# Context accumulation: high-half probabilities against both key halves in one matmul, with a two-step low-half evacuation

A Trainium2 kernel in raw Bass, reviewed for correctness before it was run.

## The reference

~~~python
import numpy as np
import jax
import jax.numpy as jnp
def _softmax(x, axis=-1):
    return jax.nn.softmax(x, axis=axis)
def _gelu(x):
    return jax.nn.gelu(x, approximate=True)
def _silu(x):
    return jax.nn.silu(x)
def _sigmoid(x):
    return jax.nn.sigmoid(x)
def _layernorm(x, axis=-1, eps=1e-05):
    m = jnp.mean(x, axis=axis, keepdims=True)
    v = jnp.var(x, axis=axis, keepdims=True)
    return (x - m) / jnp.sqrt(v + eps)
def _scatter_add(tgt, idx, src, axis=0):
    return tgt.at[idx].add(src)
def _segment_sum(src, seg, n):
    return jax.ops.segment_sum(src, seg, n)
kernel_name = 'mk_perceiver_d1_seqx_r4_8da7d9'
def setup_inputs(seed: int=0):
    np.random.seed(seed)
    _w = jnp.asarray
    def _rec_inputs():
        import jax
        import jax.numpy as jnp
        _rk = jax.random.key(seed)
        x = -0.0002928 + 1 * jax.random.normal(jax.random.fold_in(_rk, 1), (2, 256, 512), jnp.float32)
        _lenS = 256 - jax.random.randint(jax.random.fold_in(_rk, 7), (2,), 0, max(1, 256 // 4) + 1, jnp.int32)
        _lenS2 = 4096 - jax.random.randint(jax.random.fold_in(_rk, 8), (2,), 0, max(1, 4096 // 4) + 1, jnp.int32)
        _ctx_512P = jax.random.normal(jax.random.fold_in(_rk, 11), (2, 16, 128), jnp.float32)
        _ctx_512c = jax.random.dirichlet(jax.random.fold_in(_rk, 511), 0.3 * jnp.ones((16,), jnp.float32), (2, 4096))
        _ctx_512t = jnp.einsum('bsk,bkd->bsd', _ctx_512c, _ctx_512P)
        _ctx_512t = _ctx_512t * jax.lax.rsqrt(jnp.mean(jnp.square(_ctx_512t)) + 1e-12) * 0.953939
        ctx_512 = 0.000227908 + 0.99994 * (_ctx_512t + 0.3 * jax.random.normal(jax.random.fold_in(_rk, 611), (2, 4096, 128), jnp.float32))
        return (x, ctx_512)
    x, ctx_512 = _rec_inputs()
    def _L0_xattn_setup():
        import jax, jax.numpy as jnp
        import numpy as np
        B, S, L = (2, 256, 256)
        DIM_Q, H, K, D_C, D_CQ, R = (512, 16, 128, 128, 384, 64)
        def _rope_tables(length, dim):
            inv = 1.0 / 10000.0 ** (jnp.arange(0, dim, 2, dtype=jnp.float32) / dim)
            f = jnp.arange(length, dtype=jnp.float32)[:, None] * inv[None, :]
            sin = jnp.repeat(jnp.sin(f), 2, axis=-1)
            cos = jnp.repeat(jnp.cos(f), 2, axis=-1)
            return (sin, cos)
        def _rotate_half(x):
            half = x.shape[-1] // 2
            return jnp.concatenate([-x[..., half:], x[..., :half]], axis=-1)
        def _apply_rope(x, sin, cos):
            return x * cos + _rotate_half(x) * sin
        key = jax.random.key(seed)
        ks = jax.random.split(key, 8)
        return {'hidden_q': jax.random.normal(ks[0], (B, S, DIM_Q), jnp.float32), 'kv_c': jax.random.normal(ks[1], (B, L, D_C), jnp.float32), 'Wq': jax.random.normal(ks[2], (H * K, DIM_Q), jnp.float32) / np.sqrt(DIM_Q).astype(np.float32), 'w_kc_q': jax.random.normal(ks[3], (H, K, D_CQ), jnp.float32) / np.sqrt(K).astype(np.float32), 'w_kc_kv': jax.random.normal(ks[4], (H, K, D_C), jnp.float32) / np.sqrt(K).astype(np.float32), 'W_qr': jax.random.normal(ks[5], (H, D_CQ, R), jnp.float32) / np.float32(np.sqrt(D_CQ) * np.sqrt(R)), 'W_kr': jax.random.normal(ks[6], (H, D_C, R), jnp.float32) / np.sqrt(D_C).astype(np.float32), 'Wo': jax.random.normal(ks[7], (DIM_Q, H * K), jnp.float32) / np.sqrt(H * K).astype(np.float32)}
    _L0_xattn_all = _L0_xattn_setup()
    _L0_xattn_in = {k: v for k, v in _L0_xattn_all.items() if k in ('Wq', 'w_kc_q', 'w_kc_kv', 'W_qr', 'W_kr', 'Wo')}
    del _L0_xattn_all
    def _L0_attn_setup():
        import jax, jax.numpy as jnp
        import numpy as np
        B, N, D = (4, 1024, 512)
        H = 16
        KH = 16
        DK = D // H
        key = jax.random.key(seed)
        kx, kq, kk, kv, ko = jax.random.split(key, 5)
        s = 1.0 / np.sqrt(D).astype(np.float32)
        return {'x': jax.random.normal(kx, (B, N, D), jnp.float32), 'Wq': jax.random.normal(kq, (D, D), jnp.float32) * s, 'Wk': jax.random.normal(kk, (D, D), jnp.float32) * s, 'Wv': jax.random.normal(kv, (D, D), jnp.float32) * s, 'Wo': jax.random.normal(ko, (D, D), jnp.float32) * s}
    _L0_attn_all = _L0_attn_setup()
    _L0_attn_in = {k: v for k, v in _L0_attn_all.items() if k in ('Wq', 'Wk', 'Wv', 'Wo')}
    del _L0_attn_all
    def _L0_ffn_setup():
        import jax, jax.numpy as jnp
        import numpy as np
        DIM = 512
        HID = 1408
        ZERO_POINT = 128.0
        def _qlinear(x, wq, scale):
            W = (wq.astype(jnp.float32) - ZERO_POINT) * scale[:, None]
            return jnp.einsum('bsd,hd->bsh', x, W)
        key = jax.random.key(seed)
        ks = jax.random.split(key, 7)
        B, S = (4, 512)
        sg = jax.random.uniform(ks[1], (HID,)) * (0.02 / np.sqrt(DIM)) + 0.0001
        su = jax.random.uniform(ks[3], (HID,)) * (0.02 / np.sqrt(DIM)) + 0.0001
        sd = jax.random.uniform(ks[5], (DIM,)) * (0.02 / np.sqrt(HID)) + 0.0001
        return {'x': jax.random.normal(ks[0], (B, S, DIM), dtype=jnp.float32), 'wq_gate': jax.random.randint(ks[2], (HID, DIM), 0, 64, dtype=jnp.int32), 's_gate': sg, 'wq_up': jax.random.randint(ks[4], (HID, DIM), 0, 64, dtype=jnp.int32), 's_up': su, 'wq_down': jax.random.randint(ks[6], (DIM, HID), 0, 64, dtype=jnp.int32), 's_down': sd}
    _L0_ffn_all = _L0_ffn_setup()
    _L0_ffn_in = {k: v for k, v in _L0_ffn_all.items() if k in ('wq_gate', 's_gate', 'wq_up', 's_up', 'wq_down', 's_down')}
    del _L0_ffn_all
    return {'x': x, 'ctx_512': ctx_512, 'L0_xattn_Wq': _L0_xattn_in['Wq'], 'L0_xattn_w_kc_q': _L0_xattn_in['w_kc_q'], 'L0_xattn_w_kc_kv': _L0_xattn_in['w_kc_kv'], 'L0_xattn_W_qr': _L0_xattn_in['W_qr'], 'L0_xattn_W_kr': _L0_xattn_in['W_kr'], 'L0_xattn_Wo': _L0_xattn_in['Wo'], 'L0_attn_Wq': _L0_attn_in['Wq'], 'L0_attn_Wk': _L0_attn_in['Wk'], 'L0_attn_Wv': _L0_attn_in['Wv'], 'L0_attn_Wo': _L0_attn_in['Wo'], 'L0_ffn_wq_gate': _L0_ffn_in['wq_gate'], 'L0_ffn_s_gate': _L0_ffn_in['s_gate'], 'L0_ffn_wq_up': _L0_ffn_in['wq_up'], 'L0_ffn_s_up': _L0_ffn_in['s_up'], 'L0_ffn_wq_down': _L0_ffn_in['wq_down'], 'L0_ffn_s_down': _L0_ffn_in['s_down']}
def reference(x, ctx_512, L0_xattn_Wq, L0_xattn_w_kc_q, L0_xattn_w_kc_kv, L0_xattn_W_qr, L0_xattn_W_kr, L0_xattn_Wo, L0_attn_Wq, L0_attn_Wk, L0_attn_Wv, L0_attn_Wo, L0_ffn_wq_gate, L0_ffn_s_gate, L0_ffn_wq_up, L0_ffn_s_up, L0_ffn_wq_down, L0_ffn_s_down):
    import jax
    import jax.numpy as jnp
    def _L0_xattn_ref(hidden_q, kv_c, Wq, w_kc_q, w_kc_kv, W_qr, W_kr, Wo):
        import jax, jax.numpy as jnp
        import numpy as np
        B, S, L = (2, 256, 256)
        DIM_Q, H, K, D_C, D_CQ, R = (512, 16, 128, 128, 384, 64)
        def _rope_tables(length, dim):
            inv = 1.0 / 10000.0 ** (jnp.arange(0, dim, 2, dtype=jnp.float32) / dim)
            f = jnp.arange(length, dtype=jnp.float32)[:, None] * inv[None, :]
            sin = jnp.repeat(jnp.sin(f), 2, axis=-1)
            cos = jnp.repeat(jnp.cos(f), 2, axis=-1)
            return (sin, cos)
        def _rotate_half(x):
            half = x.shape[-1] // 2
            return jnp.concatenate([-x[..., half:], x[..., :half]], axis=-1)
        def _apply_rope(x, sin, cos):
            return x * cos + _rotate_half(x) * sin
        Bv, Sv, _ = hidden_q.shape
        _, Lv, _ = kv_c.shape
        q_hk = (hidden_q @ Wq.T).reshape(Bv, Sv, H, K)
        q_big = jnp.einsum('bshk,hkq->bshq', q_hk, w_kc_q)
        sin_q, cos_q = _rope_tables(Sv, D_CQ)
        q_big = _apply_rope(q_big, sin_q[None, :, None, :], cos_q[None, :, None, :])
        sin_k, cos_k = _rope_tables(Lv, D_C)
        kv_r = _apply_rope(kv_c, sin_k[None], cos_k[None])
        q_r = jnp.einsum('bshq,hqr->bhsr', q_big, W_qr)
        k_r = jnp.einsum('bld,hdr->bhlr', kv_r, W_kr)
        scores = jnp.einsum('bhsr,bhlr->bhsl', q_r, k_r)
        attn = jax.nn.softmax(scores, axis=-1)
        ctx_c = jnp.einsum('bhsl,bld->bhsd', attn, kv_r)
        ctx_lat = jnp.einsum('bhsd,hkd->bhsk', ctx_c, w_kc_kv)
        ctx = ctx_lat.transpose(0, 2, 1, 3).reshape(Bv, Sv, H * K)
        return ctx @ Wo.T
    def _L0_attn_ref(x, Wq, Wk, Wv, Wo):
        import jax, jax.numpy as jnp
        import numpy as np
        B, N, D = (4, 1024, 512)
        H = 16
        KH = 16
        DK = D // H
        b, n, d = x.shape
        q = (x @ Wq).reshape(b, n, H, DK)
        k = (x @ Wk).reshape(b, n, KH, DK)
        v = (x @ Wv).reshape(b, n, KH, DK)
        scores = jnp.einsum('bnhd,bnkd->bnhk', q, k)
        o = jnp.einsum('bnhk,bnkd->bnhd', scores, v)
        return o.reshape(b, n, d) @ Wo
    def _L0_ffn_ref(x, wq_gate, s_gate, wq_up, s_up, wq_down, s_down):
        import jax, jax.numpy as jnp
        import numpy as np
        DIM = 512
        HID = 1408
        ZERO_POINT = 128.0
        def _qlinear(x, wq, scale):
            W = (wq.astype(jnp.float32) - ZERO_POINT) * scale[:, None]
            return jnp.einsum('bsd,hd->bsh', x, W)
        gate = _qlinear(x, wq_gate, s_gate)
        gate = jax.nn.silu(gate)
        up = _qlinear(x, wq_up, s_up)
        return _qlinear(gate * up, wq_down, s_down)
    x = x + _L0_xattn_ref(_layernorm(x, axis=-1), ctx_512, L0_xattn_Wq, L0_xattn_w_kc_q, L0_xattn_w_kc_kv, L0_xattn_W_qr, L0_xattn_W_kr, L0_xattn_Wo)
    x = x + _L0_attn_ref(_layernorm(x, axis=-1), L0_attn_Wq, L0_attn_Wk, L0_attn_Wv, L0_attn_Wo)
    x = x + _L0_ffn_ref(_layernorm(x, axis=-1), L0_ffn_wq_gate, L0_ffn_s_gate, L0_ffn_wq_up, L0_ffn_s_up, L0_ffn_wq_down, L0_ffn_s_down)
    return x
_drawn_inputs = setup_inputs
def setup_inputs(seed=0):
    import zlib
    import numpy as np
    out = dict(_drawn_inputs(seed))
    spreads = {}
    factors = {'L0_ffn_s_gate': 8.0, 'L0_ffn_s_up': 8.0, 'L0_ffn_s_down': 8.0}
    for name, (base, spread) in spreads.items():
        noise = np.random.default_rng([zlib.crc32(name.encode()), seed]).standard_normal(out[name].shape)
        drawn = base * np.exp(spread * noise) if base else spread * noise
        out[name] = jnp.asarray(drawn.astype(out[name].dtype))
    for name, factor in factors.items():
        out[name] = (out[name] * factor).astype(out[name].dtype)
    return out
~~~

## The kernel before

This version passed the check below.

Parts that the change does not touch are left out, as marked.

~~~python
from contextlib import ExitStack
import numpy as np
import concourse.bass as bass
from concourse import mybir
F32 = mybir.dt.float32
F32R = mybir.dt.float32r
F16 = mybir.dt.float16
BF16 = mybir.dt.bfloat16
I32 = mybir.dt.int32
ALU = mybir.AluOpType
ACT = mybir.ActivationFunctionType
AX_X = mybir.AxisListType.X
P = 128
B, S, D = 2, 256, 512
NT = B * S // P
DC = D // P
H = 16
L = 4096
DCQ, R = 384, 64
QC = DCQ // P
CHUNK = 1024
NCH = L // CHUNK
HALF = 512
LB = L // P
TPH = S // P
NSTEP = NCH * TPH
PIECE = 512
NP = L // PIECE
HID = 1408
HC = HID // P
DK = D // H
NG = P // 8
EPS = 1e-5
ZERO_POINT = 128.0
PSCALE = 2.0 ** 14
EXP_BITS = 0x7F800000
EXP_ONE = 1 << 23
AHEAD = 9
FIRST = 5
KEPT = 6
DRAIN = 8
SPLIT_FROM, SPLIT_EVERY = 7, 8
EARLY_SIZES = 4
SPLITS = NP + H
RING = 3
TURNED = 4
SOON = 12
WO_COL = 1 + 2 * H
ROPE_TURNS = (1, 0, 2)
ROPE_STEPS = 9
NQT = B * H * TPH
def build(nc, x, ctx_kv, wq_t, w_kcq, w_qr, w_kr, w_kckv, wo_t, cos_q, sin_q, cos_k, sin_k,
          w_mix, w_gu, w_dn, s_gu, s_dn, out):
    with ExitStack() as stack:
        def sem(name):
            return stack.enter_context(nc.semaphore(name))
        def sb(st, name, shape, dt=F32):
            return st.enter_context(nc.sbuf_tensor(name, shape, dt))
        ps_s = stack.enter_context(nc.psum_tensor("ps_s", [P, 4, HALF], F32))
        ps_t = stack.enter_context(nc.psum_tensor("ps_t", [P, 2, HALF], F32))
        ps_o = stack.enter_context(nc.psum_tensor("ps_o", [P, 2, HALF], F32))
# ... lines 62 to 87 left out
        with ExitStack() as keys:
# ... lines 89 to 94 left out
            bound = sb(keys, "bound", [P, WO_COL + 1])
            power = sb(keys, "power", [P, 4, WO_COL + 1], I32)
            kscale = power[:, 2, 0:1].bitcast(F32)
            kunscale = power[:, 3, 0:1].bitcast(F32)
            wscale = power[:, 2, WO_COL:WO_COL + 1].bitcast(F32)
            wunscale = power[:, 3, WO_COL:WO_COL + 1].bitcast(F32)
            unscale = sb(keys, "unscale", [P, H])
            against = sb(keys, "against", [P, H])
            with ExitStack() as once:
                x_in1 = sb(once, "x_in1", [P, NT, D])
            with ExitStack() as st:
                xnT_hi = sb(st, "xnT_hi", [P, DC, B * S], F32R)
                xnT_lo = sb(st, "xnT_lo", [P, DC, B * S], F32R)
            kt1 = sb(keys, "kt1", [P, NP, 2, PIECE], F16)
            with ExitStack() as st:
                cs_k = sb(st, "cs_k", [P, 2, 2, PIECE])
                krot = sb(st, "krot", [P, B, PIECE])
                with ExitStack() as once:
                    wq_s = sb(once, "wq_s", [P, 2, DC, P])
                wq_lo = sb(st, "wq_lo", [P, 2, DC, P], F32R)
                wq_hi = sb(st, "wq_hi", [P, 2, DC, P], F32R)
                wkcq_s = sb(st, "wkcq_s", [P, 2, DCQ])
                wkckv_s = sb(st, "wkckv_s", [P, 2, P])
                wot_s = sb(st, "wot_s", [P, 2, D])
                cosq = sb(st, "cosq", [P, QC, S])
                sinq = sb(st, "sinq", [P, QC, S])
                qhk = sb(st, "qhk", [P, 2, B * S])
                qrot = sb(st, "qrot", [P, 2, QC, B * S])
                wqr_s = sb(st, "wqr_s", [P, 2, 2, QC, R])
                wkr_s = sb(st, "wkr_s", [P, 2, P])
                qr_s = sb(st, "qr_s", [P, B * S])
                q_size = sb(st, "q_size", [P, B * S], BF16)
                qcos = sb(st, "qcos", [P, 3, QC, B * S])
                xn = qcos[:, :, :, :].rearrange("p i c s -> p (i c s)")[:, 0:NT * D]\
                    .rearrange("p (t d) -> p t d", d=D)
            with ExitStack() as st:
                nmax = sb(st, "nmax", [P, 2, NCH])
                nrow = sb(st, "nrow", [P, 2, 1])
                rsum = sb(st, "rsum", [P, 2, NCH])
                pair_sum = sb(st, "pair_sum", [P, 2])
                lsum = sb(st, "lsum", [P, 2, 1])
                lrec = sb(st, "lrec", [P, 2, 1])
                q_raw = sb(st, "q_raw", [P, P])
                q_hi = sb(st, "q_hi", [P, 3, P], F16)
                q_lo = sb(st, "q_lo", [P, 3, P], F16)
                whole = sb(st, "whole", [P, 40])
                prob = sb(st, "prob", [P, 2, CHUNK])
                sized = sb(st, "sized", [P, KEPT, CHUNK])
                p_both = sb(st, "p_both", [P, RING, 2, CHUNK], F16)
                c_both = sb(st, "c_both", [P, 2, TPH, 2, P], F16)
                pt_both = sb(st, "pt_both", [P, TURNED, 2, CHUNK // P, P], F16)
                a_size = sb(st, "a_size", [P, B * S], BF16)
        xres = sb(stack, "xres", [P, NT, D])
        late = sb(stack, "late", [P, H, P])
        with ExitStack() as st:
            wdn_raw = sb(st, "wdn_raw", [P, HC, D], I32)
        with ExitStack() as st:
            wdn = sb(st, "wdn", [P, HC, D], F32R)
            yn = sb(st, "yn", [P, 2, D])
            nT_hi = sb(st, "nT_hi", [P, DC, TPH, P], F32R)
            nT_lo = sb(st, "nT_lo", [P, DC, TPH, P], F32R)
            wmix_hi = sb(st, "wmix_hi", [P, 3 * DC * D], F32R)
            qT = sb(st, "qT", [P, NG, P])
            kT = sb(st, "kT", [P, NG, P])
            vT = sb(st, "vT", [P, NG, P])
            vtok = sb(st, "vtok", [P, TPH, NG, DK])
            same = sb(st, "same", [P, TPH, 4, P])
            gact = late[:, 0:4, :].rearrange("p (i a) s -> p i (a s)", i=2)
            hid = late[:, 4:8, :].rearrange("p (i a) s -> p i (a s)", i=2)
            dsc = late[:, 8:12, :].rearrange("p a s -> p (a s)")
            sdn = late[:, 12:16, :].rearrange("p a s -> p (a s)")
            sgu = sb(st, "sgu", [P, HC, 2])
            mixT = sb(st, "mixT", [P, 2 * DC, P])
        kt = (kt0, kt1)
        wmix = kvr[:, :, :].rearrange("p b c -> p (b c)")
        hT_hi, hT_lo = hT[:, 0, :], hT[:, 1, :]
        x_in = [sem(f"x_in{i}") for i in range(2)]
        x_again = [sem(f"x_again{t}") for t in range(NT)]
        tab_in = sem("tab_in")
        cs_in = [sem(f"cs_in{i}") for i in range(2)]
        wq_in = [sem(f"wq_in{i}") for i in range(2)]
        wkcq_in = [sem(f"wkcq_in{i}") for i in range(2)]
        wrest_in = [sem(f"wrest_in{i}") for i in range(2)]
        wqr_in = [sem(f"wqr_in{i}") for i in range(2)]
        const_ok = sem("const_ok")
        st_ln = sem("st_ln")
        var_ok = sem("var_ok")
        rstd_ok = sem("rstd_ok")
        nmr_ok = sem("nmr_ok")
# ... lines 184 to 186 left out
        xnT_ok = sem("xnT_ok")
        wqh_ok = sem("wqh_ok")
        wq_ok = sem("wq_ok")
        a_done = sem("a_done")
        b_done = sem("b_done")
        r_done = sem("r_done")
        d_done = sem("d_done")
        c_done = sem("c_done")
        qhk_ok = sem("qhk_ok")
        qr_ok = sem("qr_ok")
        d_ok = sem("d_ok")
        qabs_ok = sem("qabs_ok")
        rope = sem("rope")
        kmax_ok = sem("kmax_ok")
        qsum_ok = sem("qsum_ok")
        wsum_ok = sem("wsum_ok")
        bound_mm = sem("bound_mm")
        bound_ok = sem("bound_ok")
        power_ok = sem("power_ok")
        krope = sem("krope")
        kt_in = [sem(f"kt_in{c}") for c in range(NCH)]
        kt_next = sem("kt_next")
        knh_done = sem("knh_done")
        kn_done = sem("kn_done")
        s_done = sem("s_done")
        m_done = sem("m_done")
        exp_done = sem("exp_done")
        pt_in = [sem(f"pt_in{i}") for i in range(TURNED)]
        hi_done = sem("hi_done")
        lo_done = sem("lo_done")
        pv_done = sem("pv_done")
        nrow_done = sem("nrow_done")
        pair_ok = sem("pair_ok")
        lsum_ok = sem("lsum_ok")
        lrec_ok = sem("lrec_ok")
        ctx_half = sem("ctx_half")
        ctx_done = sem("ctx_done")
        ctx_in = [sem(f"ctx_in{i}") for i in range(2)]
        split_raw = sem("split_raw")
        split_half = sem("split_half")
        wo_done = sem("wo_done")
        qh_done = sem("qh_done")
        q_scaled = sem("q_scaled")
        q_ready = sem("q_ready")
        wmix_in = [sem(f"wmix_in{m}") for m in range(4)]
        wdn_in = sem("wdn_in")
        wgu_in = [sem(f"wgu_in{j}") for j in range(HC)]
        full = sem("full")
        out_full = sem("out_full")
        out_free = sem("out_free")
        wmixh_ok = sem("wmixh_ok")
        wmixl_ok = sem("wmixl_ok")
        vh_ok = sem("vh_ok")
        act_free = sem("act_free")
        dve_free = sem("dve_free")
        res_ok = sem("res_ok")
        part_ok = sem("part_ok")
        yn_ok = sem("yn_ok")
        period_ok = sem("period_ok")
        mask_mm = sem("mask_mm")
        mask_ok = sem("mask_ok")
        wdn_ok = sem("wdn_ok")
        wgu_ok = sem("wgu_ok")
        gact_ok = sem("gact_ok")
        nh_ok = sem("nh_ok")
        hid_ok = sem("hid_ok")
        hh_ok = sem("hh_ok")
        h_ok = sem("h_ok")
        dsc_ok = sem("dsc_ok")
        y_ok = sem("y_ok")
        y_out = sem("y_out")
        block = stack.enter_context(nc.Block())
        x_v = x.rearrange("b (u p) d -> p (b u) d", p=P)
# ... lines 260 to 268 left out
        def split_place(k):
            if k < NP:
                return kvr[:, 1, k * PIECE:(k + 1) * PIECE], kn[:, 1, k, 0, :], kn[:, 1, k, 1, :], kscale
            h = k - NP
            return wo_abs[:, h * D:(h + 1) * D], wo16[:, h, 0, :], wo16[:, h, 1, :], wscale
# ... lines 274 to 293 left out
        KN_DONE = B * NP
        NCHUNK = NQT * NCH
        T0 = 4 * H
        @block.sync
        def _(sp):
# ... lines 299 to 355 left out
            def turn_keys(b, p, done):
                sp.wait_ge(kn_done, b * NP + p + 1)
                sp.dma_start(kt[b][:, p].rearrange("d a (c l) -> d (a c) l", l=P),
                             kn[:, b, p].rearrange("l a k -> l (a k)"), transpose=True).then_inc(done, 16)
            for p in range(NP):
                turn_keys(0, p, kt_in[p // 2])
            def turn_contexts(p):
                sp.wait_ge(ctx_done, 2 * (p + 1))
                sp.dma_start(ctx16[:, 2 * p:2 * p + 2].rearrange("d t a q -> d (t a) q"),
                             c_both[:, p % 2].rearrange("q t a d -> q (t a d)"), transpose=True)\
# ... lines 366 to 397 left out
        def _(pool):
# ... lines 399 to 410 left out
            def inverse_root(t0, n, done):
                pool.wait_ge(var_ok, done)
                nc.gpsimd.tensor_tensor(rstd[:, t0:t0 + n], mv[:, t0:t0 + n, 1], mhalf[:, 0:n],
                                        ALU.pow).then_inc(rstd_ok, 1)
            def norm_root(norm):
                k, t = NORMS.index(norm), norm[1]
                inverse_root(t, 1, 2 + k)
                pool.wait_ge(rstd_ok, 2 + k)
                nc.gpsimd.tensor_scalar(nmr[:, t:t + 1], mv[:, t, 0:1], rstd[:, t:t + 1], -1.0,
                                        ALU.mult, ALU.mult).then_inc(nmr_ok, 1)
            inverse_root(0, NT, 1)
            def kv_rope(p, i, k):
# ... lines 423 to 427 left out
                for a in range(2):
                    nc.gpsimd.tensor_tensor(rot[:, :, :, a, :], halves[:, :, :, 1 - a, :],
                                            sn[:, :, a, :].unsqueeze(1).to_broadcast([P, B, PIECE // P, P // 2]),
                                            ALU.mult).then_inc(krope, 1)
                pool.drain()
                nc.gpsimd.tensor_tensor(kv, kv, cs_k[:, i, 0, :].unsqueeze(1).to_broadcast([P, B, PIECE]),
                                        ALU.mult).then_inc(krope, 1)
                pool.drain()
                nc.gpsimd.tensor_tensor(kv, kv, krot[:, :, :], ALU.add).then_inc(krope, 1)
                pool.drain()
            with pool.Fori(0, NP // 2) as pair:
                kv_rope(2 * pair, 0, pair + 1)
                kv_rope(2 * pair + 1, 1, pair + 1)
            def split_keys(p):
                cols = slice(p * PIECE, (p + 1) * PIECE)
                nc.gpsimd.tensor_tensor(kn_raw[:, :], kvr[:, 0, cols], kscale.to_broadcast([P, PIECE]),
                                        ALU.mult).then_inc(knh_done, 1)
                pool.drain()
                nc.gpsimd.tensor_copy(kn[:, 0, p, 0, :], kn_raw[:, :]).then_inc(knh_done, 1)
                pool.drain()
                nc.gpsimd.tensor_tensor(kn[:, 0, p, 1, :], kn_raw[:, :], kn[:, 0, p, 0, :],
                                        ALU.subtract).then_inc(kn_done, 1)
                pool.drain()
            def split_query(t):
                i, h = t % 3, t // TPH % H
                nc.gpsimd.tensor_tensor(q_raw[:, :], qctx[:, t * P:(t + 1) * P],
                                        power[:, 2, 1 + h:2 + h].bitcast(F32).to_broadcast([P, P]),
                                        ALU.mult).then_inc(q_scaled, 1)
                pool.drain()
                if t >= 3:
                    pool.wait_ge(s_done, NCH * (t - 2))
                nc.gpsimd.tensor_copy(q_hi[:, i, :], q_raw[:, :]).then_inc(qh_done, 1)
                pool.drain()
                nc.gpsimd.tensor_tensor(q_lo[:, i, :], q_raw[:, :], q_hi[:, i, :], ALU.subtract).then_inc(q_ready, 1)
                pool.drain()
            def row_sum(t):
                i = t % 2
                pool.wait_ge(exp_done, NCH * (t + 1))
                nc.gpsimd.tensor_tensor(pair_sum[:, :], rsum[:, i, 0:2], rsum[:, i, 2:4], ALU.add).then_inc(pair_ok, 1)
                pool.wait_ge(pair_ok, t + 1)
                nc.gpsimd.tensor_scalar(lsum[:, i, :], pair_sum[:, 0:1], pair_sum[:, 1:2], PSCALE, ALU.add,
                                        ALU.mult).then_inc(lsum_ok, 1)
                pool.wait_ge(lsum_ok, t + 1)
                if t >= 2:
                    pool.wait_ge(ctx_done, t - 1)
                nc.gpsimd.tensor_tensor(lrec[:, i, :], lsum[:, i, :], minus[:, :], ALU.pow).then_inc(lrec_ok, 1)
            pool.wait_ge(power_ok, 4)
            pool.wait_ge(mask_mm, 1)
# ... lines 476 to 492 left out
        def _(act):
            act.dma_start(x_in1[:, 2:4, :], x_v[:, 2:4, :]).then_inc(x_in[1], 16)
            act.wait_ge(mask_mm, 1)
            nc.scalar.copy(mask[:, :], ps_o[:, 0, 0:P]).then_inc(mask_ok, 1)
            def round_wq(i, k):
                act.wait_ge(wq_in[i], 16 * k)
# ... lines 499 to 502 left out
            def take_d(h):
                act.wait_ge(d_done, h + 1)
                nc.scalar.copy(wo_abs[:, h * D:(h + 1) * D], ps_o[:, 1, :]).then_inc(d_ok, 1)
            def take_qr(p):
                act.wait_ge(r_done, p + 1)
                nc.scalar.copy(qr_s[:, :], ps_o[:, 0, :] if p == H // 2 - 1 else ps_t[:, 1, :]).then_inc(qr_ok, 1)
            def take_qabs(p):
                act.wait_ge(c_done, 2 * p + 2)
# ... lines 511 to 596 left out
            def take_context(t):
# ... lines 598 to 602 left out
                nc.scalar.mul(c_both[:, p % 2, t % TPH, 0, :], ps_o[:, t % 2, 0:P],
                              lrec[:, t % 2, :]).then_inc(ctx_half, 1)
            for n in range(NCHUNK):
                exponents(n)
# ... lines 607 to 625 left out
            take_context(NQT - 1)
            def normalise(norm):
                k, t = NORMS.index(norm), norm[1]
                act.wait_ge(nmr_ok, k + 1)
# ... lines 630 to 655 left out
            def mixed(t, j):
# ... lines 657 to 659 left out
                last.then_inc(act_free, 1)
            def norm_columns(norm):
                t = norm[1]
                act.wait_ge(full, FULL[norm])
                nc.scalar.copy(nT_hi[:, :, t % 2, :],
                               bank(norm).rearrange("p (c s) -> p c s", c=DC)).then_inc(nh_ok, 1)
            def shift_gu(j):
                n = 2 * DC * P
# ... lines 668 to 744 left out
        def _(dve):
# ... lines 746 to 751 left out
            dve.wait_ge(st_ln, 2 * NT)
            nc.vector.tensor_scalar(mv[:, :, 1], mv[:, :, 1], EPS, None, ALU.add).then_inc(var_ok, 1)
            def wq_low(h, i):
                dve.wait_ge(wqh_ok, h + 1)
                nc.vector.tensor_tensor(wq_lo[:, i, :, :], wq_s[:, i, :, :], wq_hi[:, i, :, :].bitcast(F32),
                                        ALU.subtract).then_inc(wq_ok, 1)
            wq_low(0, 0)
            dve.wait_ge(rstd_ok, 1)
            for t in range(NT):
                nc.vector.tensor_scalar(xn[:, t, :], x_in1[:, t, :], mv[:, t, 0:1], rstd[:, t:t + 1],
                                        ALU.subtract, ALU.mult).then_inc(xn_ok, 1)
            def q_rope(h):
                q = ps_s[:, 0:QC, :].rearrange("p c (b s) -> p c b s", b=B)
# ... lines 765 to 773 left out
                def by_cosine(c):
                    nc.vector.tensor_tensor(q[:, c], q[:, c], cosq[:, c, :].unsqueeze(1).to_broadcast([P, B, S]),
                                            ALU.mult).then_inc(rope, 1)
                def add(c):
                    nc.vector.tensor_tensor(o[:, c], q[:, c], r[:, c], ALU.add).then_inc(rope, 1)
                dve.wait_ge(b_done, QC * h + 1)
                by_sine(1, whole, whole).then_inc(rope, 1)
# ... lines 781 to 802 left out
            for c in range(DC):
                dve.wait_ge(xnTh_ok, c + 1)
                nc.vector.tensor_tensor(xnT_lo[:, c, :], ps_s[:, c, :], xnT_hi[:, c, :].bitcast(F32),
                                        ALU.subtract).then_inc(xnT_ok, 1)
            wq_low(1, 1)
            dve.wait_ge(tab_in, 32)
# ... lines 809 to 818 left out
            def powers(k, c0, c1, done):
# ... lines 820 to 823 left out
                nc.vector.tensor_scalar(power[:, 1, c0:c1], power[:, 0, c0:c1], float(15 * EXP_ONE), -1.0, ALU.max,
                                        ALU.mult).then_inc(power_ok, 1)
                dve.wait_ge(power_ok, done + 2)
                nc.vector.tensor_scalar(power[:, 2, c0:c1], power[:, 1, c0:c1], float(268 * EXP_ONE), None,
                                        ALU.add).then_inc(power_ok, 1)
                nc.vector.tensor_scalar(power[:, 3, c0:c1], power[:, 1, c0:c1], -1.0, -float(14 * EXP_ONE), ALU.mult,
                                        ALU.add).then_inc(power_ok, 1)
            def back_to_scores(k, c0, c1, last, done):
                powers(k, c0, last, done)
                dve.wait_ge(power_ok, done + 4)
                heads = slice(c0 - 1, c1 - 1)
                nc.vector.tensor_scalar(unscale[:, heads], power[:, 3, c0:c1].bitcast(F32), kunscale, None,
                                        ALU.mult).then_inc(power_ok, 1)
                dve.wait_ge(power_ok, done + 5)
                nc.vector.tensor_scalar(against[:, heads], unscale[:, heads], -1.0, None, ALU.mult).then_inc(power_ok, 1)
            def largest_weights():
                dve.wait_ge(bound_ok, 3)
                nc.vector.tensor_reduce(bound[:, WO_COL:WO_COL + 1], bound[:, 1 + H:WO_COL], AX_X,
                                        ALU.max).then_inc(power_ok, 1)
                dve.wait_ge(power_ok, 4 + 6 + 1)
            powers(0, 0, 1, 0)
            for h in range(NP + 4, H):
                wq_low(h, h % 2)
                q_rope(h - 1)
            back_to_scores(1, 1, 1 + SOON, 1 + SOON, 4)
            q_rope(H - 1)
            def take_lo(n):
                dve.wait_ge(hi_done, n + 1)
                nc.vector.scalar_tensor_tensor(out=p_lo(n), in0=prob[:, n % 2, :], scalar=PSCALE,
                                               in1=p_hi(n), op0=ALU.mult, op1=ALU.subtract).then_inc(lo_done, 1)
            def chunk_maximum(n):
                dve.wait_ge(s_done, n + 1)
                i, c = n // NCH % 2, n % NCH
                if c == 0 and n >= 2 * NCH:
                    dve.wait_ge(nrow_done, n // NCH - 1)
                h = head_of(n)
                if n >= KEPT:
                    dve.wait_ge(exp_done, n - KEPT + 1)
                nc.vector.tensor_scalar(sized[:, n % KEPT, :], flat(slot(n)), against[:, h:h + 1], None, ALU.mult,
                                        ALU.min, accum_out=nmax[:, i, c:c + 1]).then_inc(m_done, 1)
            def row_maximum(t):
                dve.wait_ge(m_done, NCH * (t + 1))
                if t >= 2:
                    dve.wait_ge(exp_done, NCH * (t - 1))
                nc.vector.tensor_reduce(nrow[:, t % 2, :], nmax[:, t % 2, :], AX_X, ALU.min).then_inc(nrow_done, 1)
            def low_half(k):
                dve.wait_ge(split_half, k + 1)
                _, hi, lo, _ = split_place(k)
                nc.vector.tensor_tensor(lo, kn_raw[:, :], hi, ALU.subtract)\
                  .then_inc(kn_done if k < NP else wo_done, 1)
            def context_low(t):
                dve.wait_ge(ctx_half, t + 1)
                c = c_both[:, t // TPH % 2, t % TPH]
                nc.vector.scalar_tensor_tensor(out=c[:, 1, :], in0=ps_o[:, t % 2, 0:P], scalar=lrec[:, t % 2, :],
                                               in1=c[:, 0, :], op0=ALU.mult, op1=ALU.subtract).then_inc(ctx_done, 1)
            def layer_norm(norm):
                k = NORMS.index(norm)
                kind, t = norm
                if kind == "x":
                    dve.wait_ge(x_again[t], 16)
                    if t < 3:
                        dve.wait_ge(full, FULL["c", t])
                    else:
                        dve.wait_ge(out_full, 1)
                    nc.vector.scalar_tensor_tensor(out=xres[:, t, :], in0=out_bank(t), scalar=un_out[:, :],
                                                   in1=xres[:, t, :], op0=ALU.mult, op1=ALU.add).then_inc(out_free, 1)
                    dve.wait_ge(out_free, t + 1)
                else:
                    dve.wait_ge(full, FULL["mo", t])
                    nc.vector.tensor_tensor(xres[:, t, :], bank(("mo", t)), xres[:, t, :],
                                            ALU.add).then_inc(dve_free, 1)
                    dve.wait_ge(dve_free, FREE["mo", t])
                nc.vector.bn_stats(stats[:, t, :], xres[:, t, :]).then_inc(st_ln, 1)
                dve.wait_ge(st_ln, 2 * NT + 2 * k + 1)
                nc.vector.bn_aggr(mv[:, t, :], stats[:, t, :]).then_inc(st_ln, 1)
                dve.wait_ge(st_ln, 2 * NT + 2 * k + 2)
                nc.vector.tensor_scalar(mv[:, t, 1:2], mv[:, t, 1:2], EPS, None, ALU.add).then_inc(var_ok, 1)
            def look_ahead(n):
                chunk_maximum(n)
                if n % NCH == NCH - 1:
                    row_maximum(n // NCH)
            for n in range(FIRST):
                look_ahead(n)
            for n in range(NCHUNK):
                if n + FIRST < NCHUNK:
                    look_ahead(n + FIRST)
                if n % NCH == 1 and n >= 2 * NCH:
                    context_low(n // NCH - 2)
                take_lo(n)
                k = (n - SPLIT_FROM) // SPLIT_EVERY
                if 0 <= k < SPLITS and (n - SPLIT_FROM) % SPLIT_EVERY == 2:
                    low_half(k)
                if n == 4 * NCH + 2:
                    largest_weights()
                    back_to_scores(2, 1 + SOON, 1 + H, WO_COL + 1, 4 + 6 + 1)
                    nc.vector.tensor_scalar(un_out[:, :], wunscale, kunscale, None, ALU.mult).then_inc(power_ok, 1)
            context_low(NQT - 2)
            context_low(NQT - 1)
# ... lines 922 to 940 left out
            def mix_low(m):
                dve.wait_ge(wmixh_ok, m + 1)
                cols = slice(m * DC * D, (m + 1) * DC * D)
                nc.vector.tensor_tensor(wmix_lo[:, cols], wmix[:, cols], wmix_hi[:, cols].bitcast(F32),
                                        ALU.subtract).then_inc(wmixl_ok, 1)
            def same_token(t, j):
                dve.wait_ge(full, FULL["s", t, j])
                if j:
                    dve.wait_ge(full, FULL["o", t, j - 1])
                nc.vector.tensor_tensor(same[:, t % 2, :, :], bank(("s", t, j)).rearrange("p (g s) -> p g s", g=4),
                                        mask[:, :].unsqueeze(1).to_broadcast([P, 4, P]), ALU.mult).then_inc(dve_free, 1)
            def norm_low(norm):
                t = norm[1]
                dve.wait_ge(nh_ok, NORM_TURNS.index(norm) + 1)
                nc.vector.tensor_tensor(nT_lo[:, :, t % 2, :], bank(norm).rearrange("p (c s) -> p c s", c=DC),
                                        nT_hi[:, :, t % 2, :].bitcast(F32), ALU.subtract).then_inc(dve_free, 1)
            def gate_up(p, j):
                n = HC * p + j
# ... lines 959 to 961 left out
                nc.vector.scalar_tensor_tensor(out=hid[:, n % 2, :], in0=bank(("gu", p, j))[:, S:2 * S],
                                               scalar=sgu[:, j, 1:2], in1=gact[:, n % 2, :], op0=ALU.mult,
                                               op1=ALU.mult).then_inc(dve_free, 1)
            def hidden_low(p, j):
                n = HC * p + j
                dve.wait_ge(hh_ok, n + 1)
                cols = slice(j * S, (j + 1) * S)
                nc.vector.tensor_tensor(hT_lo[:, cols], hid[:, n % 2, :], hT_hi[:, cols].bitcast(F32),
                                        ALU.subtract).then_inc(h_ok, 1)
            def finish(t):
                dve.wait_ge(full, FULL["down", t])
                if t:
                    dve.wait_ge(y_ok, t)
                nc.vector.tensor_tensor(dsc, bank(("down", t)), sdn, ALU.mult).then_inc(dve_free, 1)
                dve.wait_ge(dve_free, FREE["down", t])
                nc.vector.tensor_tensor(xres[:, t, :], dsc, xres[:, t, :], ALU.add).then_inc(y_ok, 1)
            dve.wait_ge(mask_ok, 1)
            layer_norm(("x", 0))
# ... lines 980 to 1032 left out
        def _(pe):
            pe.wait_ge(const_ok, 5)
            pe.wait_ge(period_ok, 2)
            nc.tensor.matmul(ps_o[:, 0, 0:P], period, period, start=True, stop=True).then_inc(mask_mm, 1)
            def q_head(h, i, first=False):
                pe.wait_ge(wq_ok, h + 1)
                if not first:
# ... lines 1040 to 1047 left out
                last.then_inc(a_done, 1)
            def q_wide(h, i, k, first=False):
                pe.wait_ge(wkcq_in[i], 16 * k)
                pe.wait_ge(qhk_ok, h + 1)
# ... lines 1052 to 1106 left out
            for p in range(H // 2 - 1):
# ... lines 1108 to 1111 left out
                if p == 4:
                    pe.wait_ge(qabs_ok, 2 * p)
                    pe.wait_ge(kmax_ok, NP + 1)
                    add_up(ps_o[:, 0, 0:1], kmax[:, NP:NP + 1])
                if p == 6:
                    pe.wait_ge(qsum_ok, SOON)
                    add_up(ps_o[:, 0, 0:SOON], qsum[:, 0:SOON])
                q_wide(2 * p + 3, 1, p + 2)
                if 2 * p + 4 < H:
                    q_head(2 * p + 4, 0)
                value_weights(2 * p + 3)
                q_absorbed(p)
            def free_slot(k):
                if k >= RING:
                    pe.wait_ge(m_done, k - RING + 1)
                elif k == 0:
                    pe.wait_ge(qhk_ok, H)
                    pe.wait_ge(qr_ok, H // 2 - 1)
                else:
                    pe.wait_ge(rope, ROPE_STEPS * H)
                    pe.wait_ge(qabs_ok, H - 2)
            def scores(n):
                b, t, c = n // (NCHUNK // B), n // NCH, n % NCH
                free_slot(n)
                if c == 0:
                    pe.wait_ge(q_ready, t + 1)
                if t == 0:
                    pe.wait_ge(kt_in[c], 16 * 2)
                elif n == NCHUNK // B:
                    pe.wait_ge(kt_next, 16 * NP)
                for a in range(2):
                    o = slot(n)[:, a, :]
                    hi, lo = kt[b][:, 2 * c + a, 0, :], kt[b][:, 2 * c + a, 1, :]
                    nc.tensor.matmul(o, q_hi[:, t % 3, :], hi, start=True, stop=False)
                    nc.tensor.matmul(o, q_hi[:, t % 3, :], lo, start=False, stop=False)
                    last = nc.tensor.matmul(o, q_lo[:, t % 3, :], hi, start=False, stop=True)
                last.then_inc(s_done, 1)
            def weighed_keys(n):
                b, t, c = n // (NCHUNK // B), n // NCH, n % NCH
                if c == 0 and t >= 2:
                    pe.wait_ge(ctx_done, t - 1)
                if n < NCH:
                    pe.wait_ge(kn_done, 2 * (n + 1))
                elif n == NCHUNK // B:
                    pe.wait_ge(kn_done, KN_DONE)
                o = ps_o[:, t % 2, 0:P]
                pe.wait_ge(pt_in[n % TURNED], 16 * (n // TURNED + 1))
                pt_hi, pt_lo = pt_both[:, n % TURNED, 0], pt_both[:, n % TURNED, 1]
                per = PIECE // P
                for k in range(CHUNK // P):
                    p, keys = 2 * c + k // per, slice(k % per * P, (k % per + 1) * P)
                    nc.tensor.matmul(o, pt_hi[:, k, :], kn[:, b, p, 0, keys], start=(n % NCH + k == 0), stop=False)
                    nc.tensor.matmul(o, pt_hi[:, k, :], kn[:, b, p, 1, keys], start=False, stop=False)
                for k in range(CHUNK // P):
                    p, keys = 2 * c + k // per, slice(k % per * P, (k % per + 1) * P)
                    last = nc.tensor.matmul(o, pt_lo[:, k, :], kn[:, b, p, 0, keys], start=False,
                                            stop=(c == NCH - 1 and k == CHUNK // P - 1))
                last.then_inc(pv_done, 1)
            scores(0)
            scores(1)
            scores(2)
            scores(3)
            q_rotated(H // 2 - 1)
            scores(4)
            scores(5)
            q_absorbed(H // 2 - 1)
            for n in range(6, AHEAD):
                scores(n)
            pe.wait_ge(qabs_ok, H)
            def empty(item):
                k = TAIL.index(item)
                if k >= BANKS:
                    before = TAIL[k - BANKS]
                    if before[0] == "c":
                        pe.wait_ge(out_free, before[1] + 1)
                    elif before[0] in ACT_TAKES or before[:2] in ACT_TAKES:
                        pe.wait_ge(act_free, FREE[before])
                    else:
                        pe.wait_ge(dve_free, FREE[before])
                elif k == 6:
                    pe.wait_ge(ctx_done, NQT)
                else:
                    pe.wait_ge(m_done, NCHUNK)
                return bank(item)
            def context_head(t, h):
                if h == 0:
                    for i in range(2):
                        pe.wait_ge(ctx_in[i], 16 * (NQT // 8) * (t // TPH + 1))
                    if t < 3:
                        empty(("c", t))
                    else:
                        pe.wait_ge(ctx_done, NQT)
                    pe.wait_ge(wo_done, H)
                n = ctx_tile(t, h) // P
                o = out_bank(t)
                nc.tensor.matmul(o, ctx16[:, n, 0, :], wo16[:, h, 0, :], start=(h == 0), stop=False)
                nc.tensor.matmul(o, ctx16[:, n, 0, :], wo16[:, h, 1, :], start=False, stop=False)
                last = nc.tensor.matmul(o, ctx16[:, n, 1, :], wo16[:, h, 0, :], start=False, stop=(h == H - 1))
                if h == H - 1:
                    last.then_inc(full if t < 3 else out_full, 1)
            for n in range(NCHUNK):
                if n == 3 * NCH:
                    pe.wait_ge(ctx_done, 2)
                    pe.wait_ge(qsum_ok, H)
                    pe.wait_ge(wsum_ok, H)
# ... lines 1217 to 1371 left out
MIX_EARLY = _pair("s", 0, 0) + _pair("vt", 0)
# ... lines 1373 to 1375 left out
LATE = _pair("s", 1, 0) + _gate_up(0, 0, 1) + _pair("vt", 1) + _pair("s", 1, 1) + _gate_up(0, 1, 2)
# ... lines 1377 to 1379 left out
TAIL = ([("c", 0), ("c", 1), ("c", 2), ("x", 0), ("x", 1)] + _mix_in(0, "qkv")
        + MIX_EARLY + [("x", 2), ("mo", 0), ("x", 3), ("mo", 1)] + _mix_in(1, "qkv") + [("f", 0), ("f", 1)] + LATE
        + [("f", 2), ("f", 3), ("down", 0), ("down", 1)] + _gate_up(1, 0, HC) + [("down", 2), ("down", 3)])
BANKS = 7
EARLY_GU = 4
ACT_TAKES = ("q", "vt", ("o", 0), ("o", 2))
FULL = {item: k + 1 for k, item in enumerate(TAIL)}
FREE = {}
# ... lines 1388 to 1390 left out
NORMS = [("x", 0), ("x", 1), ("x", 2), ("x", 3), ("f", 0), ("f", 1), ("f", 2), ("f", 3)]
NORM_TURNS = NORMS
# ... lines 1393 to 1402 left out
def kernel(x, ctx_512, L0_xattn_Wq, L0_xattn_w_kc_q, L0_xattn_w_kc_kv, L0_xattn_W_qr, L0_xattn_W_kr,
# ... lines 1404 to 1442 left out
    for name, a in ins.items():
        a = np.ascontiguousarray(a)
        arrays[f"{name}_dram"] = a
        aps[name] = nc.dram_tensor(f"{name}_dram", list(a.shape), mybir.dt.from_np(a.dtype), kind="ExternalInput").ap()
    out = nc.dram_tensor("out_dram", [B, S, D], F32, kind="ExternalOutput").ap()
# ... lines 1448 to 1451 left out
~~~

## The change

The change merges the two matmuls that share `pt_hi` as stationary operand into one matmul whose moving operand covers the high and low key halves. The two products accumulate side by side in 256 columns of the context bank, while `pt_lo` times the high keys still adds to the first 128 columns. VectorE then joins the two sums when it forms the low fp16 half of the context, through a small fp32 scratch `c_rest` and a new semaphore `ctx_rest`. This halves the number of high-half matmul instructions and spares repeated weight loads.

~~~diff
--- before.py
+++ after.py
@@ -143,8 +143,9 @@
                 p_both = sb(st, "p_both", [P, RING, 2, CHUNK], F16)
                 c_both = sb(st, "c_both", [P, 2, TPH, 2, P], F16)
                 pt_both = sb(st, "pt_both", [P, TURNED, 2, CHUNK // P, P], F16)
                 a_size = sb(st, "a_size", [P, B * S], BF16)
+                c_rest = sb(st, "c_rest", [P, P])
         xres = sb(stack, "xres", [P, NT, D])
         late = sb(stack, "late", [P, H, P])
         with ExitStack() as st:
             wdn_raw = sb(st, "wdn_raw", [P, HC, D], I32)
@@ -219,8 +220,9 @@
         pair_ok = sem("pair_ok")
         lsum_ok = sem("lsum_ok")
         lrec_ok = sem("lrec_ok")
         ctx_half = sem("ctx_half")
+        ctx_rest = sem("ctx_rest")
         ctx_done = sem("ctx_done")
         ctx_in = [sem(f"ctx_in{i}") for i in range(2)]
         split_raw = sem("split_raw")
         split_half = sem("split_half")
@@ -872,11 +874,14 @@
                 nc.vector.tensor_tensor(lo, kn_raw[:, :], hi, ALU.subtract)\
                   .then_inc(kn_done if k < NP else wo_done, 1)
             def context_low(t):
                 dve.wait_ge(ctx_half, t + 1)
-                c = c_both[:, t // TPH % 2, t % TPH]
-                nc.vector.scalar_tensor_tensor(out=c[:, 1, :], in0=ps_o[:, t % 2, 0:P], scalar=lrec[:, t % 2, :],
-                                               in1=c[:, 0, :], op0=ALU.mult, op1=ALU.subtract).then_inc(ctx_done, 1)
+                c, norm = c_both[:, t // TPH % 2, t % TPH], lrec[:, t % 2, :]
+                nc.vector.scalar_tensor_tensor(out=c_rest[:, :], in0=ps_o[:, t % 2, P:2 * P], scalar=norm,
+                                               in1=c[:, 0, :], op0=ALU.mult, op1=ALU.subtract).then_inc(ctx_rest, 1)
+                dve.wait_ge(ctx_rest, t + 1)
+                nc.vector.scalar_tensor_tensor(out=c[:, 1, :], in0=ps_o[:, t % 2, 0:P], scalar=norm,
+                                               in1=c_rest[:, :], op0=ALU.mult, op1=ALU.add).then_inc(ctx_done, 1)
             def layer_norm(norm):
                 k = NORMS.index(norm)
                 kind, t = norm
                 if kind == "x":
@@ -1153,16 +1158,16 @@
                 if n < NCH:
                     pe.wait_ge(kn_done, 2 * (n + 1))
                 elif n == NCHUNK // B:
                     pe.wait_ge(kn_done, KN_DONE)
+                both = ps_o[:, t % 2, 0:2 * P].rearrange("q (a d) -> q a d", a=2)
                 o = ps_o[:, t % 2, 0:P]
                 pe.wait_ge(pt_in[n % TURNED], 16 * (n // TURNED + 1))
                 pt_hi, pt_lo = pt_both[:, n % TURNED, 0], pt_both[:, n % TURNED, 1]
                 per = PIECE // P
                 for k in range(CHUNK // P):
                     p, keys = 2 * c + k // per, slice(k % per * P, (k % per + 1) * P)
-                    nc.tensor.matmul(o, pt_hi[:, k, :], kn[:, b, p, 0, keys], start=(n % NCH + k == 0), stop=False)
-                    nc.tensor.matmul(o, pt_hi[:, k, :], kn[:, b, p, 1, keys], start=False, stop=False)
+                    nc.tensor.matmul(both, pt_hi[:, k, :], kn[:, b, p, :, keys], start=(n % NCH + k == 0), stop=False)
                 for k in range(CHUNK // P):
                     p, keys = 2 * c + k // per, slice(k % per * P, (k % per + 1) * P)
                     last = nc.tensor.matmul(o, pt_lo[:, k, :], kn[:, b, p, 0, keys], start=False,
                                             stop=(c == NCH - 1 and k == CHUNK // P - 1))
~~~

## The check

The check is the build for the chip, then a run in the instruction-level simulator with its race detector on. The run must end, and the outputs must be finite and agree with the reference within bounds. The ways it can end:

A. it passes
B. a data race: two accesses to the same memory (SBUF, PSUM or DRAM) that nothing orders, a PSUM bank conflict among them
C. a semaphore race: a wait that different increments can meet, or an increment or clear that is not ordered with a wait and can change what the wait sees
D. deadlock or hang: instructions wait on each other for ever, whether the build finds the cycle, the simulator stops, or the run times out
E. NaN or inf turns up in an output or on the way
F. wrong values: finite, but they differ from the reference by more than the check allows
G. a read of memory that was never written or still holds another tile's data, or an access out of bounds
H. the build refuses the kernel: no space, an operand or instruction that the hardware rules do not allow, or a check of the builder such as low-precision accumulation
I. the chip stops the program with an error

## The review, before the run

**Matmul shapes (safe).** `kn[:, b, p, :, keys]` is `[128, 2, 128]`, and `both` is columns 0:256 of one bank viewed as `[128, 2, 128]`. That is 256 fp32 columns, within one bank.

**Accumulation bits (safe).** The first matmul of a tile has `start=True` over both halves. Later matmuls accumulate, and `pt_lo` adds only to 0:128. One group at a time uses the bank. Columns 128:256 never see `stop=True`. The Trainium skill's PSUM page says that flag has no observable effect on hardware, so only a check of the build or the simulator could object.

**PSUM reuse (safe in shown code).** `ctx_done` now comes from the second DVE read. PE waits `ctx_done >= t-1` before tile t, so both reads of tile t-2 are finished. DVE's read of columns 128:256 follows `ctx_half`. ACT must have waited for the tile's last matmul first, and PE completes in order. Earlier full-bank uses (`take_d`, `take_qr`) already covered 0:512. The statistics matmuls around `n == 3 * NCH` are not shown. If they used bank 1 without a reader wait, they would collide, whatever the columns.

**Numerics (safe).** The result is `lo*norm - c_hi`, then `+ hi*norm`, both in fp32. The low sum is roughly 2^-11 of the high sum, so the residual still fits fp16.

**Space (safe).** The attention scope sums to about 66.8 KB per partition, and `c_rest` adds 512 bytes. The preceding query scope at the same base takes about 76.8 KB and fits. `c_rest` lands over `qcos`. Its first write comes after `chunk_maximum` has waited on scores that required `rope` to be complete. Tail buffers at that offset appear to be filled only after all contexts are done.

**RAW on `c_rest` (safe).** `dve.wait_ge(ctx_rest, t + 1)` stands between the write and the read.

**WAR on `c_rest` (least trusted).** There is one scratch buffer for all 64 tiles. The second instruction of `context_low(t-1)` reads it and increments `ctx_done` to t. The first instruction of `context_low(t)` overwrites it after waiting only for `ctx_half >= t+1`.

That wait does not imply `ctx_done >= t`. ACT's `take_context(t)` follows `lrec_ok`, whose Pool producer waits only `ctx_done >= t-1`. PE's wait is also `t-1`. Both leave tile t-1 unordered.

Inside the loop other waits help:
- After `context_low(t-1)` at `n = 4(t+1)+1`, the next trip runs a chunk maximum and then `row_maximum`. DVE there waits on its own later `m_done`, which implies the old read is complete.
- Tile 61 to tile 62 is probably covered by `lo_done` to `hi_done` through reuse of `prob`, though ACT's wait is not shown.

At the end nothing helps. `context_low(NQT - 2)` and `context_low(NQT - 1)` stand back to back with no instruction between them. `ctx_half = 64` can be reached without tile 62's second DVE instruction having finished. The write of `c_rest` for tile 63 against the read for tile 62 rests on program order alone.

Elsewhere this kernel does not rely on that order:
- `finish` waits `y_ok` before rewriting `dsc`, which only DVE writes and reads.
- `chunk_maximum` waits `nrow_done` before rewriting `nmax`.
- Pool drains after the last read of `q_raw`.

These waits suggest the detector wants same-engine reuse ordered by a semaphore. The missing line would be `if t: dve.wait_ge(ctx_done, t)`, or two alternating scratch slots. If the detector takes in-order issue as enough for write-after-read, the version passes.

**Semaphores and hangs (safe).** `ctx_rest` has one incrementer and one waiter on DVE, one increment per tile. `ctx_done` still gets exactly one increment per tile, so all its thresholds hold.

Chances: A 39, B 50, C 1, D 1, E 1, F 2, G 2, H 3, I 1.

Forecast: B

## The result

The version failed with a data race.

~~~text
RaceCondition: Single-core race (core 0)
WRITE(c_rest) without proper synchronization with prior op READ(c_rest) which is DVE instruction #946, but this WRITE is only synchronized with DVE instructions through #945.
Prior Instruction I-6899 : DVE TensorScalarPtr wait:S[ctx_rest]>=63 out=[dt.float16@c_both_set+640:[[1024, 128], [1, 128]]] in=[dt.float32@ps_o_set:[[1024, 128], [1, 128]], dt.float32@lrec_set:[[2, 128], [1, 1]], dt.float32@c_rest_set:[[128, 128], [1, 128]]] op0=AluOpType.mult reverse0=False op1=AluOpType.add reverse1=False apply_transpose=False is_tensor_scalar_addr=False is_scalar_tensor_tensor=True is_tensor_tensor_scan=False negate_second_output=False  update:S[ctx_done]++1
Current Instruction I-6901 : DVE TensorScalarPtr wait:S[ctx_half]>=64 out=[dt.float32@c_rest_set:[[128, 128], [1, 128]]] in=[dt.float32@ps_o_set+640:[[1024, 128], [1, 128]], dt.float32@lrec_set+1:[[2, 128], [1, 1]], dt.float16@c_both_set+768:[[1024, 128], [1, 128]]] op0=AluOpType.mult reverse0=False op1=AluOpType.subtract reverse1=False apply_transpose=False is_tensor_scalar_addr=False is_scalar_tensor_tensor=True is_tensor_tensor_scan=False negate_second_output=False  update:S[ctx_rest]++1
~~~

## The repair

A later version passed the same check. Against the failing version:

~~~diff
--- before.py
+++ after.py
@@ -138,19 +138,19 @@
                 q_hi = sb(st, "q_hi", [P, 3, P], F16)
                 q_lo = sb(st, "q_lo", [P, 3, P], F16)
                 whole = sb(st, "whole", [P, 40])
                 prob = sb(st, "prob", [P, 2, CHUNK])
                 sized = sb(st, "sized", [P, KEPT, CHUNK])
                 p_both = sb(st, "p_both", [P, RING, 2, CHUNK], F16)
                 c_both = sb(st, "c_both", [P, 2, TPH, 2, P], F16)
                 pt_both = sb(st, "pt_both", [P, TURNED, 2, CHUNK // P, P], F16)
                 a_size = sb(st, "a_size", [P, B * S], BF16)
-                c_rest = sb(st, "c_rest", [P, P])
+                c_rest = sb(st, "c_rest", [P, 2, P])
         xres = sb(stack, "xres", [P, NT, D])
         late = sb(stack, "late", [P, H, P])
         with ExitStack() as st:
             wdn_raw = sb(st, "wdn_raw", [P, HC, D], I32)
         with ExitStack() as st:
             wdn = sb(st, "wdn", [P, HC, D], F32R)
             yn = sb(st, "yn", [P, 2, D])
             nT_hi = sb(st, "nT_hi", [P, DC, TPH, P], F32R)
             nT_lo = sb(st, "nT_lo", [P, DC, TPH, P], F32R)
@@ -870,23 +870,23 @@
                 nc.vector.tensor_reduce(nrow[:, t % 2, :], nmax[:, t % 2, :], AX_X, ALU.min).then_inc(nrow_done, 1)
             def low_half(k):
                 dve.wait_ge(split_half, k + 1)
                 _, hi, lo, _ = split_place(k)
                 nc.vector.tensor_tensor(lo, kn_raw[:, :], hi, ALU.subtract)\
                   .then_inc(kn_done if k < NP else wo_done, 1)
             def context_low(t):
                 dve.wait_ge(ctx_half, t + 1)
                 c, norm = c_both[:, t // TPH % 2, t % TPH], lrec[:, t % 2, :]
-                nc.vector.scalar_tensor_tensor(out=c_rest[:, :], in0=ps_o[:, t % 2, P:2 * P], scalar=norm,
+                nc.vector.scalar_tensor_tensor(out=c_rest[:, t % 2, :], in0=ps_o[:, t % 2, P:2 * P], scalar=norm,
                                                in1=c[:, 0, :], op0=ALU.mult, op1=ALU.subtract).then_inc(ctx_rest, 1)
                 dve.wait_ge(ctx_rest, t + 1)
                 nc.vector.scalar_tensor_tensor(out=c[:, 1, :], in0=ps_o[:, t % 2, 0:P], scalar=norm,
-                                               in1=c_rest[:, :], op0=ALU.mult, op1=ALU.add).then_inc(ctx_done, 1)
+                                               in1=c_rest[:, t % 2, :], op0=ALU.mult, op1=ALU.add).then_inc(ctx_done, 1)
             def layer_norm(norm):
                 k = NORMS.index(norm)
                 kind, t = norm
                 if kind == "x":
                     dve.wait_ge(x_again[t], 16)
                     if t < 3:
                         dve.wait_ge(full, FULL["c", t])
                     else:
                         dve.wait_ge(out_full, 1)
~~~

## Which parts matter

Each of these was run through the same check:

- only the part of the repair at lines 147 to 147 (from `c_rest = sb(st, "c_rest", [P, P])`) of the failing version: was refused by the build ("AssertionError: scalar_tensor_tensor free size mismatch: AP[0] has 256 elements per partition, AP[1] has 128 elements per partition /   line 1453, in kernel: build(nc, out=out, **aps) /   line 746, in build: @block.vector")
- only the part of the repair at lines 879 to 879 (from `nc.vector.scalar_tensor_tensor(out=c_rest[:, :], in0=ps_o[:, t % 2, P:`) of the failing version: was refused by the build ("IndexError: too many indices for AP: access pattern is 2-dimensional, but 3 were indexed /   line 1453, in kernel: build(nc, out=out, **aps) /   line 746, in build: @block.vector")
- only the part of the repair at lines 883 to 883 (from `in1=c_rest[:, :], op0=ALU.mult, op1=ALU.add).then_inc(ctx_done, 1)`) of the failing version: was refused by the build ("IndexError: too many indices for AP: access pattern is 2-dimensional, but 3 were indexed /   line 1453, in kernel: build(nc, out=out, **aps) /   line 746, in build: @block.vector")
- the repair without its part at lines 147 to 147 (from `c_rest = sb(st, "c_rest", [P, P])`) of the failing version: was refused by the build ("IndexError: too many indices for AP: access pattern is 2-dimensional, but 3 were indexed /   line 1453, in kernel: build(nc, out=out, **aps) /   line 746, in build: @block.vector")
- the repair without its part at lines 879 to 879 (from `nc.vector.scalar_tensor_tensor(out=c_rest[:, :], in0=ps_o[:, t % 2, P:`) of the failing version: was refused by the build ("AssertionError: scalar_tensor_tensor free size mismatch: AP[0] has 256 elements per partition, AP[1] has 128 elements per partition /   line 1453, in kernel: build(nc, out=out, **aps) /   line 746, in build: @block.vector")
- the repair without its part at lines 883 to 883 (from `in1=c_rest[:, :], op0=ALU.mult, op1=ALU.add).then_inc(ctx_done, 1)`) of the failing version: was refused by the build ("AssertionError: scalar_tensor_tensor free size mismatch: AP[0] has 128 elements per partition, AP[2] has 256 elements per partition /   line 1453, in kernel: build(nc, out=out, **aps) /   line 746, in build: @block.vector")

## Why

The fault is a single fp32 scratch buffer, `c_rest = sb(st, "c_rest", [P, P])`, reused by every tile. No wait in `context_low` asks that the previous tile has finished reading it.

In `context_low(t)` the first DVE instruction writes `c_rest[:, :]`. After `dve.wait_ge(ctx_rest, t + 1)` the second reads it and increments `ctx_done`. The next write waits only on `dve.wait_ge(ctx_half, t + 1)`.

The tool's operands name the trips:
- The prior instruction waits `ctx_rest>=63`, so t = 62. Its output `c_both_set+640` is 512 for `62 // 2 % 2 = 1`, plus 0, plus 128 for the low half.
- The current instruction waits `ctx_half>=64`, so t = 63. Its input `ps_o_set+640` is bank 1 (512) plus column 128.

These are the two calls `context_low(NQT - 2)` and `context_low(NQT - 1)`, which stand back to back after the loop.

The wait `ctx_rest>=63` orders DVE behind tile 62's first instruction, which by code order is the natural reading of #945. Tile 62's second instruction is #946. Its completion is announced by `ctx_done` reaching 63, and tile 63's write does not depend on that. PE and Pool ask for `ctx_done` of `t-1` for tile t, which is 62 here. That covers tile 61's read and leaves tile 62's open. The detector does not accept DVE issue order as ordering the read before the write.

Earlier trips escape because of work between the calls. For tiles 0 to 60 the in-loop call sits at n = 4(t+2)+1. The following trip still has look-ahead work, a chunk maximum followed by `row_maximum(t + 3)`. That waits for an `m_done` increment from a DVE instruction issued after the read. Tile 61 is called at n = 253, with no look-ahead left, so any ordering against tile 62 has to come from another wait. The `prob` hand-over between ACT and `take_lo` is the likely one, but its ACT side is among the lines left out. The tool reported the 62/63 pair and not that one.

The repair gives `c_rest` two slots, indexed by `t % 2`. Tile 63's write now lands apart from tile 62's read. The slot was last read by tile t-2, and `ctx_done >= t-1` stands upstream of the tile's first matmul and of `lrec`. Both feed the ACT copy that raises `ctx_half`. So reuse is ordered by existing semaphores, and the repair cures the race.

All three changed lines belong to one change. Every partial run was refused by the build for a shape or indexing mismatch. Those runs show the lines must go together but say nothing about the race on their own. The merged matmul and the 256-column accumulation are untouched by the repair and pass with it.

A smaller repair would add `if t: dve.wait_ge(ctx_done, t)` before the first instruction (not run).

## On a chip

Nothing shown settles whether a chip would go wrong. The Trainium skill's VectorE page records stale same-engine reads after writes without a semaphore, but it reports no write overtaking an earlier instruction's read. With the strict in-order VectorE queue, actual harm here looks unlikely, though that is an inference.

## The review in hindsight

The review forecast B and named the pair that failed. The deciding step compared `ctx_half >= t+1` with the upstream `ctx_done >= t-1` and saw that tile t-1 stays unordered. It then asked, call by call, which other DVE wait happens to intervene. That led to the two calls after the loop, with "no instruction between them".

It also read the detector's standard from neighbouring code: `finish` waits `y_ok` before rewriting `dsc`, although in the code shown nothing but DVE uses `dsc`. Of the two remedies it offered, the alternating slots are the repair that passed; the added wait was not run. It left the 61 to 62 pair as probable, because ACT's wait is in lines left out, and no run contradicts that. The evidence printed here shows no flaw in the review's reasoning.

## What to carry to other kernels

When a one-instruction step becomes two with a scratch buffer between them, check two orders: the read after the write, and the next trip's write after this trip's read. Here the race detector did not take issue order for the second, although both instructions are on one in-order engine, and existing semaphores ordered it once there were two slots. Check the peeled calls after a loop separately, because the waits that protect the scratch inside the loop may be gone there. Before choosing two alternating slots, check that the semaphores order trip t's write after trip t-2's read, the last trips included.
